# A change to a kernel

A Trainium2 kernel in raw Bass. Each change is traced through the code before it is run; then its result is given, and at the end why.

## The inputs

From the reference program:

~~~python
kernel_name = 'mk_conv_preact_d1_conv_nchw512_05ad7e'
_drawn_inputs = setup_inputs
def setup_inputs(seed: int = 0):
    np.random.seed(seed)
    _w = jnp.asarray
    def _rec_inputs():
        import jax
        import jax.numpy as jnp
        _gk = jax.random.key(seed)
        x = -8.268e-05 + 0.9999 * jax.random.normal(jax.random.fold_in(_gk, 1), (32, 512, 56, 56), jnp.float32)
        return x
    x = _rec_inputs()
    def _L0_conv_setup():
        import jax, jax.numpy as jnp
        import numpy as np
        IN_C = 512
        OUT_C = 512
        S = 1
        EPS = 1e-05
        key = jax.random.key(seed)
        k1, k2 = jax.random.split(key)
        x = jax.random.normal(k1, (32, IN_C, 56, 56), dtype=jnp.float32)
        conv = jax.random.normal(k2, (IN_C + (OUT_C - 1) * S, 1, 1), dtype=jnp.float32)
        gamma = jnp.ones((OUT_C,), dtype=jnp.float32)
        beta = jnp.zeros((OUT_C,), dtype=jnp.float32)
        return {'x': x, 'conv': conv, 'gamma': gamma, 'beta': beta}
    _L0_conv_all = _L0_conv_setup()
    _L0_conv_in = {k: v for k, v in _L0_conv_all.items() if k in ('conv', 'gamma', 'beta', )}
    del _L0_conv_all
    return {
        "x": x,
        "L0_conv_conv": _L0_conv_in["conv"],
        "L0_conv_gamma": _L0_conv_in["gamma"],
        "L0_conv_beta": _L0_conv_in["beta"],
    }
def setup_inputs(seed=0):
    import zlib
    import numpy as np
    out = dict(_drawn_inputs(seed))
    spreads = {'L0_conv_gamma': (1.0, 0.2), 'L0_conv_beta': (0.0, 0.1)}
    factors = {}
    for name, (base, spread) in spreads.items():
        noise = np.random.default_rng([zlib.crc32(name.encode()), seed]).standard_normal(out[name].shape)
        drawn = base * np.exp(spread * noise) if base else spread * noise
        out[name] = jnp.asarray(drawn.astype(out[name].dtype))
    for name, factor in factors.items():
        out[name] = (out[name] * factor).astype(out[name].dtype)
    return out
~~~

## The kernel

This version passes the check below.

~~~python
from contextlib import ExitStack
import numpy as np
import concourse.bass as bass
from concourse import mybir
F32 = mybir.dt.float32
F16 = mybir.dt.float16
ALU = mybir.AluOpType
ACT = mybir.ActivationFunctionType
AX_X = mybir.AxisListType.X
P = 128
GROUPS = 32
GN_EPS = 1e-5
BN_EPS = 1e-5
G_SCALE = 64.0
W_MAX = 1024.0
def conv_block_kernel(nc, x, conv, gamma, beta, group_avg, out):
    B, C, S = x.shape
    CT = C // P
    NCH = 7
    N = S // NCH
    PAIRS = B // 2
    U = 2 * NCH
    WCOLS = (2 * CT - 1) * P
    NBANK = 7
    TAPS = conv.shape[0]
    x_v = x.rearrange("b (t p) s -> b p t s", p=P)
    out_v = out.rearrange("b (t p) s -> b p t s", p=P)
    y_scratch = nc.dram_tensor("y_scratch", (B, C, S), F32, kind="Internal").ap()
    y_v = y_scratch.rearrange("b (t p) s -> b p t s", p=P)
    hankel_src = bass.AP(conv.tensor, 0, [[1, P], [1, WCOLS]])
    conv_rows = bass.AP(conv.tensor, 0, [[0, P], [1, TAPS]])
    with ExitStack() as ctx:
        def sb(name, shape, dt=F32):
            return ctx.enter_context(nc.sbuf_tensor(name, shape, dt))
        def sem(name):
            return ctx.enter_context(nc.semaphore(name))
        xbuf = sb("xbuf", [P, 2, CT, S])
        split = sb("split", [P, 2, 2, CT, N], F16)
        y_sb = sb("y_sb", [P, 2, CT, N])
        hankel = sb("hankel", [P, WCOLS])
        taps = sb("taps", [P, TAPS])
        w_hi = sb("w_hi", [P, WCOLS], F16)
        w_lo = sb("w_lo", [P, WCOLS], F16)
        gavg = sb("gavg", [P, P])
        gam = sb("gam", [P, CT])
        bet = sb("bet", [P, CT])
        w_scale = sb("w_scale", [P, 4])
        x_stats = sb("x_stats", [P, CT, NCH, 6])
        x_mv = sb("x_mv", [P, CT, 2])
        g_mean = sb("g_mean", [P, CT])
        dev = sb("dev", [P, CT])
        dev2 = sb("dev2", [P, CT])
        g_e = sb("g_e", [P, CT])
        g_var = sb("g_var", [P, CT])
        g_std = sb("g_std", [P, CT])
        g_r = sb("g_r", [P, CT])
        g_t = sb("g_t", [P, CT])
        coef = sb("coef", [P, 2, 2, CT])
        y_stats = sb("y_stats", [P, CT, NCH, 6])
        y_mv = sb("y_mv", [P, CT, B, 2])
        y_mv1 = sb("y_mv1", [P, CT, 2])
        fence = sb("fence", [P, 1])
        m_stats = sb("m_stats", [P, CT, 6])
        m_mv = sb("m_mv", [P, CT, 2])
        v_sum = sb("v_sum", [P, CT])
        b_var = sb("b_var", [P, CT])
        b_std = sb("b_std", [P, CT])
        b_r = sb("b_r", [P, CT])
        b_t = sb("b_t", [P, CT])
        bn_a = sb("bn_a", [P, CT])
        bn_b = sb("bn_b", [P, CT])
        banks = [ctx.enter_context(nc.psum_tensor(f"y_ps{i}", [P, 512], F32)) for i in range(NBANK)]
        stat_ps = ctx.enter_context(nc.psum_tensor("stat_ps", [P, 512], F32))
        conv_in = sem("conv_in")
        const_in = sem("const_in")
        x_in = [[sem(f"x_in_{h}_{k}") for k in range(NCH)] for h in range(2)]
        w_ready = sem("w_ready")
        mv_ready = sem("mv_ready")
        gm_ready = sem("gm_ready")
        ge_ready = sem("ge_ready")
        gv_ready = sem("gv_ready")
        var_ready = sem("var_ready")
        std_ready = sem("std_ready")
        coef_ready = sem("coef_ready")
        g_ready = sem("g_ready")
        hi_ready = sem("hi_ready")
        lo_ready = sem("lo_ready")
        y_done = sem("y_done")
        y_moved = sem("y_moved")
        y_counted = sem("y_counted")
        y_out = [sem(f"y_out_{i}") for i in range(2)]
        dve_link = sem("dve_link")
        bvar_ready = sem("bvar_ready")
        bstd_ready = sem("bstd_ready")
        bn_ready = sem("bn_ready")
        xy_in = [sem(f"xy_in_{i}") for i in range(CT)]
        relu_ready = sem("relu_ready")
        sum_ready = sem("sum_ready")
        out_done = [sem(f"out_done_{i}") for i in range(CT)]
        block = ctx.enter_context(nc.Block())
        def cols(k):
            return slice(k * N, (k + 1) * N)
        @block.sync
        def _(sp):
            sp.dma_start(taps[:, :], conv_rows).then_inc(conv_in, 16)
            sp.dma_start(hankel[:, :], hankel_src).then_inc(conv_in, 16)
            sp.dma_start(gavg[:, :], group_avg).then_inc(const_in, 16)
            with nc.allow_non_contiguous_dma(reason="two vectors of 512 values"):
                sp.dma_start(gam[:, :], gamma.rearrange("(t p) -> p t", p=P)).then_inc(const_in, 16)
                sp.dma_start(bet[:, :], beta.rearrange("(t p) -> p t", p=P)).then_inc(const_in, 16)
            def load_x(image, h, k):
                sp.dma_start(xbuf[:, h, :, cols(k)], x_v[image][:, :, cols(k)]).then_inc(x_in[h][k], 16)
            def store_y(image, k, parity, n):
                sp.wait_ge(y_moved, CT * (n + 1))
                sp.dma_start(y_v[image][:, :, cols(k)], y_sb[:, parity]).then_inc(y_out[parity], 16)
            for l in range(U):
                load_x(l // NCH, l // NCH, l % NCH)
            def pair(j, first=False, last=False):
                for l in range(U):
                    h, k = l // NCH, l % NCH
                    n = U * j + l
                    if not (first and l < 2):
                        c = (l - 2) % U
                        store_y(2 * j + (l - 2) // NCH, c % NCH, l % 2, n - 2)
                    if not last:
                        sp.wait_ge(lo_ready, n + 1)
                        load_x(2 * j + 2 + h, h, k)
            pair(0, first=True)
            with sp.Fori(1, PAIRS - 1) as j:
                pair(j)
            pair(PAIRS - 1, last=True)
            for l in range(U - 2, U):
                store_y(B - 1, l % NCH, l % 2, U * (PAIRS - 1) + l)
            for parity in range(2):
                sp.wait_ge(y_out[parity], 16 * (NCH * PAIRS))
            def load_xy(image, ct, first=False):
                if not first:
                    sp.wait_ge(sum_ready, CT * (image - 1) + ct + 1)
                sp.dma_start(xbuf[:, 0, ct], x_v[image][:, ct]).then_inc(xy_in[ct], 16)
                if not first:
                    sp.wait_ge(out_done[ct], 16 * image)
                sp.dma_start(xbuf[:, 1, ct], y_v[image][:, ct]).then_inc(xy_in[ct], 16)
            sp.wait_ge(lo_ready, U * PAIRS)
            for ct in range(CT):
                load_xy(0, ct, first=True)
            with sp.Fori(1, B) as i:
                for ct in range(CT):
                    load_xy(i, ct)
            for ct in range(CT):
                sp.wait_ge(out_done[ct], 16 * B)
        @block.vector
        def _(dve):
            v = nc.vector
            links = [0, 0]
            def link(ins):
                links[1] += 1
                ins.then_inc(dve_link, 1)
                dve.wait_ge(dve_link, links[0] + links[1])
            def count_x(h, k, use):
                dve.wait_ge(x_in[h][k], 16 * use)
                for ct in range(CT):
                    last = v.bn_stats(x_stats[:, ct, k, :], xbuf[:, h, ct, cols(k)])
                return last
            def pass_wait(source):
                v.tensor_copy(fence[:, :], source)
            def channel_moments():
                pass_wait(x_stats[:, 0, NCH - 1, 0:1])
                for ct in range(CT):
                    last = v.bn_aggr(x_mv[:, ct, :], x_stats[:, ct, :, :].rearrange("p k s -> p (k s)"))
                last.then_inc(mv_ready, 1)
            def second_moments(image):
                dve.wait_ge(gm_ready, image + 1)
                link(v.tensor_copy(g_mean[:, :], stat_ps[:, 0:CT]))
                link(v.tensor_tensor(dev[:, :], x_mv[:, :, 0], g_mean[:, :], ALU.subtract))
                link(v.tensor_tensor(dev2[:, :], dev[:, :], dev[:, :], ALU.mult))
                v.tensor_tensor(g_e[:, :], x_mv[:, :, 1], dev2[:, :], ALU.add).then_inc(ge_ready, 1)
            def variance(image):
                dve.wait_ge(gv_ready, image + 1)
                v.tensor_scalar(g_var[:, :], stat_ps[:, CT:2 * CT], GN_EPS, None, ALU.add).then_inc(var_ready, 1)
            def newton(r, t, var, std):
                link(v.reciprocal(r, std))
                link(v.tensor_tensor(t, r, r, ALU.mult))
                link(v.tensor_tensor(t, t, var, ALU.mult))
                link(v.tensor_scalar(t, t, -0.5, 1.5, ALU.mult, ALU.add))
            def coefficients(image, h):
                dve.wait_ge(std_ready, image + 1)
                newton(g_r[:, :], g_t[:, :], g_var[:, :], g_std[:, :])
                link(v.scalar_tensor_tensor(coef[:, h, 0, :], g_r[:, :], G_SCALE, g_t[:, :], ALU.mult, ALU.mult))
                v.scalar_tensor_tensor(coef[:, h, 1, :], g_mean[:, :], -1.0, coef[:, h, 0, :],
                                       ALU.mult, ALU.mult).then_inc(coef_ready, 1)
            def make_lo(h, k, parity, n):
                dve.wait_ge(hi_ready, n + 1)
                v.tensor_tensor(split[:, parity, 1], xbuf[:, h, :, cols(k)], split[:, parity, 0],
                                ALU.subtract).then_inc(lo_ready, 1)
            def count_y(k, parity, n):
                dve.wait_ge(y_moved, CT * (n + 1))
                for ot in range(CT):
                    last = v.bn_stats(y_stats[:, ot, k, :], y_sb[:, parity, ot, :])
                last.then_inc(y_counted, 1)
            def image_moments(image, n):
                dve.wait_ge(y_counted, n + 1)
                pass_wait(y_stats[:, 0, NCH - 1, 0:1])
                for ot in range(CT):
                    last = v.bn_aggr(y_mv1[:, ot, :], y_stats[:, ot, :, :].rearrange("p k s -> p (k s)"))
                link(last)
                return v.tensor_copy(y_mv[:, :, image, :], y_mv1[:, :, :])
            dve.wait_ge(conv_in, 32)
            link(v.tensor_reduce(w_scale[:, 0:1], taps[:, :], AX_X, ALU.max, apply_absolute_value=True))
            link(v.tensor_scalar(w_scale[:, 0:1], w_scale[:, 0:1], 1e-15, 1.0 / W_MAX, ALU.max, ALU.mult))
            link(v.reciprocal(w_scale[:, 1:2], w_scale[:, 0:1]))
            link(v.tensor_scalar(hankel[:, :], hankel[:, :], w_scale[:, 1:2], None, ALU.mult))
            link(v.tensor_copy(w_hi[:, :], hankel[:, :]))
            v.tensor_tensor(w_lo[:, :], hankel[:, :], w_hi[:, :], ALU.subtract).then_inc(w_ready, 1)
            link(v.tensor_scalar(w_scale[:, 3:4], w_scale[:, 1:2], G_SCALE, None, ALU.mult))
            link(v.tensor_tensor(w_scale[:, 2:3], w_scale[:, 3:4], w_scale[:, 3:4], ALU.mult))
            link(v.tensor_scalar(w_scale[:, 2:3], w_scale[:, 2:3], BN_EPS, None, ALU.mult))
            for k in range(NCH):
                last = count_x(0, k, 1)
            link(last)
            channel_moments()
            second_moments(0)
            variance(0)
            coefficients(0, 0)
            links[0], links[1] = links[0] + links[1], 0
            prologue_links = links[0] - 1
            PER_IMAGE = 1 + 3 + 4 + 1 + 1
            def pair(j, first=False, last=False):
                for l in range(U):
                    h, k = l // NCH, l % NCH
                    n = U * j + l
                    image = 2 * j + h
                    if k == 0:
                        links[0], links[1] = prologue_links + PER_IMAGE * image, int(first and h == 0)
                    if not (last and h == 1):
                        use = j + 1 + h
                        for kx in range(2 * k, min(2 * k + 2, NCH)):
                            stats = count_x(1 - h, kx, use)
                        if k == 3:
                            link(stats)
                            channel_moments()
                        if k == 4:
                            second_moments(image + 1)
                        if k == 5:
                            variance(image + 1)
                        if k == 6:
                            coefficients(image + 1, 1 - h)
                            assert links[1] == PER_IMAGE
                    make_lo(h, k, l % 2, n)
                    if not (first and l < 2):
                        count_y((l - 2) % NCH, l % 2, n - 2)
                    if k == 1 and not (first and h == 0):
                        image_moments(image - 1, n - 2)
            pair(0, first=True)
            with dve.Fori(1, PAIRS - 1) as j:
                pair(j)
            pair(PAIRS - 1, last=True)
            for l in range(U - 2, U):
                count_y(l % NCH, l % 2, U * (PAIRS - 1) + l)
            links[0], links[1] = prologue_links + PER_IMAGE * (B - 1) + 1, 0
            link(image_moments(B - 1, U * PAIRS - 1))
            for ot in range(CT):
                last = v.bn_stats(m_stats[:, ot, :], y_mv[:, ot, :, 0])
            link(last)
            for ot in range(CT):
                v.bn_aggr(m_mv[:, ot, :], m_stats[:, ot, :])
            link(v.tensor_reduce(v_sum[:, :], y_mv[:, :, :, 1], AX_X, ALU.add))
            link(v.scalar_tensor_tensor(b_var[:, :], v_sum[:, :], 1.0 / B, m_mv[:, :, 1], ALU.mult, ALU.add))
            v.tensor_scalar(b_var[:, :], b_var[:, :], w_scale[:, 2:3], None, ALU.add).then_inc(bvar_ready, 1)
            dve.wait_ge(bstd_ready, 1)
            newton(b_r[:, :], b_t[:, :], b_var[:, :], b_std[:, :])
            dve.wait_ge(const_in, 48)
            link(v.tensor_tensor(b_r[:, :], b_r[:, :], b_t[:, :], ALU.mult))
            link(v.tensor_tensor(bn_a[:, :], b_r[:, :], gam[:, :], ALU.mult))
            link(v.tensor_tensor(b_t[:, :], m_mv[:, :, 0], bn_a[:, :], ALU.mult))
            v.tensor_tensor(bn_b[:, :], bet[:, :], b_t[:, :], ALU.subtract).then_inc(bn_ready, 1)
            with dve.Fori(0, B) as i:
                for ct in range(CT):
                    dve.wait_ge(relu_ready, CT * i + ct + 1)
                    v.tensor_tensor(xbuf[:, 1, ct], xbuf[:, 1, ct], xbuf[:, 0, ct],
                                    ALU.add).then_inc(sum_ready, 1)
        @block.scalar
        def _(act):
            a = nc.scalar
            def std(image):
                act.wait_ge(var_ready, image + 1)
                a.activation(g_std[:, :], g_var[:, :], ACT.Sqrt).then_inc(std_ready, 1)
            def normalise(h, k, n):
                for ct in range(CT):
                    last = a.activation(xbuf[:, h, ct, cols(k)], xbuf[:, h, ct, cols(k)], ACT.Identity,
                                        bias=coef[:, h, 1, ct:ct + 1], scale=coef[:, h, 0, ct:ct + 1])
                last.then_inc(g_ready, 1)
            def make_hi(h, k, parity, n, free):
                act.wait_ge(g_ready, n + 1)
                if free:
                    act.wait_ge(y_done, CT * (n - 1))
                a.copy(split[:, parity, 0], xbuf[:, h, :, cols(k)]).then_inc(hi_ready, 1)
            def move_y(l, n, turn, reused):
                parity = l % 2
                if reused:
                    act.wait_ge(y_out[parity], 16 * turn)
                    act.wait_ge(y_counted, n - 1)
                for ot in range(CT):
                    act.wait_ge(y_done, CT * n + ot + 1)
                    a.copy(y_sb[:, parity, ot, :], banks[(CT * l + ot) % NBANK][:, 0:N]).then_inc(y_moved, 1)
            std(0)
            def pair(j, first=False, last=False):
                for l in range(U):
                    h, k = l // NCH, l % NCH
                    n = U * j + l
                    if k == 0:
                        act.wait_ge(coef_ready, 2 * j + h + 1)
                    normalise(h, k, n)
                    early = first and l < 2
                    if not early:
                        turn = NCH * j + (l - 2) // 2
                        move_y((l - 2) % U, n - 2, turn, not (first and l < 4))
                    make_hi(h, k, l % 2, n, not early)
                    if k == 5 and not (last and h == 1):
                        std(2 * j + h + 1)
            pair(0, first=True)
            with act.Fori(1, PAIRS - 1) as j:
                pair(j)
            pair(PAIRS - 1, last=True)
            for l in range(U - 2, U):
                move_y(l, U * (PAIRS - 1) + l, NCH * (PAIRS - 1) + l // 2, True)
            act.wait_ge(bvar_ready, 1)
            a.activation(b_std[:, :], b_var[:, :], ACT.Sqrt).then_inc(bstd_ready, 1)
            act.wait_ge(bn_ready, 1)
            def relu(image, ct):
                act.wait_ge(xy_in[ct], 32 * (image + 1))
                a.activation(xbuf[:, 1, ct], xbuf[:, 1, ct], ACT.Relu, bias=bn_b[:, ct:ct + 1],
                             scale=bn_a[:, ct:ct + 1]).then_inc(relu_ready, 1)
            def store(image, ct):
                act.wait_ge(sum_ready, CT * image + ct + 1)
                act.dma_start(out_v[image][:, ct], xbuf[:, 1, ct]).then_inc(out_done[ct], 16)
            relu(0, 0)
            for ct in range(1, CT):
                relu(0, ct)
                store(0, ct - 1)
            with act.Fori(1, B) as i:
                for ct in range(CT):
                    if ct == 0:
                        store(i - 1, CT - 1)
                        relu(i, ct)
                    else:
                        relu(i, ct)
                        store(i, ct - 1)
            store(B - 1, CT - 1)
        @block.tensor
        def _(pe):
            t = nc.tensor
            def group_means(image):
                pe.wait_ge(mv_ready, image + 1)
                t.matmul(stat_ps[:, 0:CT], gavg[:, :], x_mv[:, :, 0], start=True, stop=True).then_inc(gm_ready, 1)
            def group_variances(image):
                pe.wait_ge(ge_ready, image + 1)
                t.matmul(stat_ps[:, CT:2 * CT], gavg[:, :], g_e[:, :], start=True, stop=True).then_inc(gv_ready, 1)
            def products(l, n, first):
                parity = l % 2
                pe.wait_ge(lo_ready, n + 1)
                for ot in range(CT):
                    if not (first and CT * l + ot < NBANK):
                        pe.wait_ge(y_moved, CT * n + ot + 1 - NBANK)
                    ps = banks[(CT * l + ot) % NBANK][:, 0:N]
                    for ct in range(CT):
                        tile = slice((ct + ot) * P, (ct + ot + 1) * P)
                        hi, lo = split[:, parity, 0, ct, :], split[:, parity, 1, ct, :]
                        t.matmul(ps, w_hi[:, tile], hi, start=(ct == 0), stop=False)
                        t.matmul(ps, w_hi[:, tile], lo, start=False, stop=False)
                        mm = t.matmul(ps, w_lo[:, tile], hi, start=False, stop=(ct == CT - 1))
                    mm.then_inc(y_done, 1)
            pe.wait_ge(const_in, 48)
            group_means(0)
            group_variances(0)
            pe.wait_ge(w_ready, 1)
            def pair(j, first=False, last=False):
                for l in range(U):
                    h, k = l // NCH, l % NCH
                    if k == 3 and not (last and h == 1):
                        group_means(2 * j + h + 1)
                    if k == 4 and not (last and h == 1):
                        group_variances(2 * j + h + 1)
                    products(l, U * j + l, first)
            pair(0, first=True)
            with pe.Fori(1, PAIRS - 1) as j:
                pair(j)
            pair(PAIRS - 1, last=True)
def kernel(x, L0_conv_conv, L0_conv_gamma, L0_conv_beta):
    import concourse.bacc as bacc
    from concourse.bass_utils import run_bass_kernel_spmd
    B, C, H, W = x.shape
    members = C // GROUPS
    group_avg = np.kron(np.eye(P // members), np.full((members, members), 1.0 / members)).astype(np.float32)
    arrays = {
        "x": np.ascontiguousarray(x).reshape(B, C, H * W),
        "conv": np.ascontiguousarray(L0_conv_conv).reshape(-1),
        "gamma": np.ascontiguousarray(L0_conv_gamma),
        "beta": np.ascontiguousarray(L0_conv_beta),
        "group_avg": group_avg,
    }
    nc = bacc.Bacc("TRN2", target_bir_lowering=False, num_devices=1)
    aps = [nc.dram_tensor(n, a.shape, F32, kind="ExternalInput").ap() for n, a in arrays.items()]
    out = nc.dram_tensor("out", (B, C, H * W), F32, kind="ExternalOutput").ap()
    conv_block_kernel(nc, *aps, out)
    r = run_bass_kernel_spmd(nc, [arrays], core_ids=[0])
    return r.results[0]["out"].reshape(B, C, H, W)
~~~

## The check

Each version is built for the chip and then run in the instruction-level simulator with its race detector on. The run must end, and the outputs must be finite and agree with the reference within bounds. A version can fail by a data race, a semaphore race, a deadlock, NaN or inf, wrong values, a read of memory that it has not written, or a refusal by the build. The simulator fills memory that was never written with NaN and refuses most reads of bytes that still belong to an earlier tile.

## Change 1, to the kernel above

~~~diff
--- before.py
+++ after.py
@@ -13,6 +13,8 @@
 BN_EPS = 1e-5
 G_SCALE = 64.0
 W_MAX = 1024.0
+SPILLED = (3, 6, 10, 13)
+STORE_LAG = 4
 def conv_block_kernel(nc, x, conv, gamma, beta, group_avg, out):
     B, C, S = x.shape
     CT = C // P
@@ -23,10 +25,24 @@
     WCOLS = (2 * CT - 1) * P
     NBANK = 7
     TAPS = conv.shape[0]
-    x_v = x.rearrange("b (t p) s -> b p t s", p=P)
-    out_v = out.rearrange("b (t p) s -> b p t s", p=P)
-    y_scratch = nc.dram_tensor("y_scratch", (B, C, S), F32, kind="Internal").ap()
-    y_v = y_scratch.rearrange("b (t p) s -> b p t s", p=P)
+    NSP = len(SPILLED)
+    FORMED = [l for l in range(U) if l not in SPILLED]
+    NF = len(FORMED)
+    assert NF % 2 == 0 and FORMED[:2] == [0, 1]
+    RESULTS = []
+    for l in range(U):
+        if l in SPILLED:
+            RESULTS.append((l, 0))
+        else:
+            r = FORMED.index(l) - 2
+            RESULTS.append((FORMED[r], 0) if r >= 0 else (FORMED[r + NF], -1))
+    PLACE = {l: q + (U if offset else 0) for q, (l, offset) in enumerate(RESULTS)}
+    RELEASE = [PLACE[FORMED[r - 2]] + 1 - 2 - (U if r < 2 else 0) for r in range(NF)]
+    pairs = "(j h) (t p) s -> j h p t s"
+    x_v = x.rearrange(pairs, h=2, p=P)
+    out_v = out.rearrange(pairs, h=2, p=P)
+    y_scratch = nc.dram_tensor("y_scratch", (PAIRS, NSP, P, CT * N), F32, kind="Internal").ap()
+    y_v = y_scratch.rearrange("j i p (t s) -> j i p t s", t=CT)
     hankel_src = bass.AP(conv.tensor, 0, [[1, P], [1, WCOLS]])
     conv_rows = bass.AP(conv.tensor, 0, [[0, P], [1, TAPS]])
     with ExitStack() as ctx:
@@ -36,7 +52,9 @@
             return ctx.enter_context(nc.semaphore(name))
         xbuf = sb("xbuf", [P, 2, CT, S])
         split = sb("split", [P, 2, 2, CT, N], F16)
-        y_sb = sb("y_sb", [P, 2, CT, N])
+        y_sb = sb("y_sb", [P, NSP, CT, N])
+        g2 = sb("g2", [P, 2, CT, N])
+        r2 = sb("r2", [P, 2, CT, N])
         hankel = sb("hankel", [P, WCOLS])
         taps = sb("taps", [P, TAPS])
         w_hi = sb("w_hi", [P, WCOLS], F16)
@@ -56,6 +74,7 @@
         g_r = sb("g_r", [P, CT])
         g_t = sb("g_t", [P, CT])
         coef = sb("coef", [P, 2, 2, CT])
+        coef_all = sb("coef_all", [P, B, 2, CT])
         y_stats = sb("y_stats", [P, CT, NCH, 6])
         y_mv = sb("y_mv", [P, CT, B, 2])
         y_mv1 = sb("y_mv1", [P, CT, 2])
@@ -71,6 +90,7 @@
         bn_b = sb("bn_b", [P, CT])
         banks = [ctx.enter_context(nc.psum_tensor(f"y_ps{i}", [P, 512], F32)) for i in range(NBANK)]
         stat_ps = ctx.enter_context(nc.psum_tensor("stat_ps", [P, 512], F32))
+        banks2 = banks + [stat_ps]
         conv_in = sem("conv_in")
         const_in = sem("const_in")
         x_in = [[sem(f"x_in_{h}_{k}") for k in range(NCH)] for h in range(2)]
@@ -88,15 +108,21 @@
         y_done = sem("y_done")
         y_moved = sem("y_moved")
         y_counted = sem("y_counted")
-        y_out = [sem(f"y_out_{i}") for i in range(2)]
+        y_out = [sem(f"y_out_{i}") for i in range(NSP)]
         dve_link = sem("dve_link")
         bvar_ready = sem("bvar_ready")
         bstd_ready = sem("bstd_ready")
         bn_ready = sem("bn_ready")
-        xy_in = [sem(f"xy_in_{i}") for i in range(CT)]
+        y_back = [sem(f"y_back_{i}") for i in range(NSP)]
+        coef2_ready = sem("coef2_ready")
+        g2_ready = sem("g2_ready")
+        hi2_ready = sem("hi2_ready")
+        lo2_ready = sem("lo2_ready")
+        y2_done = sem("y2_done")
         relu_ready = sem("relu_ready")
+        spill_link = sem("spill_link")
         sum_ready = sem("sum_ready")
-        out_done = [sem(f"out_done_{i}") for i in range(CT)]
+        out_done = [sem(f"out_done_{i}") for i in range(U)]
         block = ctx.enter_context(nc.Block())
         def cols(k):
             return slice(k * N, (k + 1) * N)
@@ -108,46 +134,69 @@
             with nc.allow_non_contiguous_dma(reason="two vectors of 512 values"):
                 sp.dma_start(gam[:, :], gamma.rearrange("(t p) -> p t", p=P)).then_inc(const_in, 16)
                 sp.dma_start(bet[:, :], beta.rearrange("(t p) -> p t", p=P)).then_inc(const_in, 16)
-            def load_x(image, h, k):
-                sp.dma_start(xbuf[:, h, :, cols(k)], x_v[image][:, :, cols(k)]).then_inc(x_in[h][k], 16)
-            def store_y(image, k, parity, n):
-                sp.wait_ge(y_moved, CT * (n + 1))
-                sp.dma_start(y_v[image][:, :, cols(k)], y_sb[:, parity]).then_inc(y_out[parity], 16)
+            def at(view, i, base):
+                return view[base] if type(i) is int else view[base:][i]
+            def chunk(view, i, base, l):
+                return at(view, i, base)[l // NCH][:, :, cols(l % NCH)]
+            def load_x(i, base, l):
+                h, k = l // NCH, l % NCH
+                sp.dma_start(xbuf[:, h, :, cols(k)], chunk(x_v, i, base, l)).then_inc(x_in[h][k], 16)
+            def store_y(i, base, l):
+                slot = SPILLED.index(l)
+                sp.wait_ge(y_moved, CT * (NSP * (i + base) + slot + 1))
+                sp.dma_start(at(y_v, i, base)[slot], y_sb[:, slot]).then_inc(y_out[slot], 16)
             for l in range(U):
-                load_x(l // NCH, l // NCH, l % NCH)
-            def pair(j, first=False, last=False):
+                load_x(0, 0, l)
+            def pair(i, base, first=False, last=False):
                 for l in range(U):
-                    h, k = l // NCH, l % NCH
-                    n = U * j + l
-                    if not (first and l < 2):
-                        c = (l - 2) % U
-                        store_y(2 * j + (l - 2) // NCH, c % NCH, l % 2, n - 2)
-                    if not last:
-                        sp.wait_ge(lo_ready, n + 1)
-                        load_x(2 * j + 2 + h, h, k)
-            pair(0, first=True)
-            with sp.Fori(1, PAIRS - 1) as j:
-                pair(j)
-            pair(PAIRS - 1, last=True)
+                    lagged = (l - 2) % U
+                    if lagged in SPILLED and not (first and l < 2):
+                        store_y(i, base + (l - 2) // U, lagged)
+                    sp.wait_ge(lo_ready, U * (i + base) + l + 1)
+                    load_x(i, 0 if last else base + 1, l)
+            pair(0, 0, first=True)
+            with sp.Fori(0, PAIRS - 2) as i:
+                pair(i, 1)
+            pair(0, PAIRS - 1, last=True)
             for l in range(U - 2, U):
-                store_y(B - 1, l % NCH, l % 2, U * (PAIRS - 1) + l)
-            for parity in range(2):
-                sp.wait_ge(y_out[parity], 16 * (NCH * PAIRS))
-            def load_xy(image, ct, first=False):
-                if not first:
-                    sp.wait_ge(sum_ready, CT * (image - 1) + ct + 1)
-                sp.dma_start(xbuf[:, 0, ct], x_v[image][:, ct]).then_inc(xy_in[ct], 16)
-                if not first:
-                    sp.wait_ge(out_done[ct], 16 * image)
-                sp.dma_start(xbuf[:, 1, ct], y_v[image][:, ct]).then_inc(xy_in[ct], 16)
-            sp.wait_ge(lo_ready, U * PAIRS)
-            for ct in range(CT):
-                load_xy(0, ct, first=True)
-            with sp.Fori(1, B) as i:
-                for ct in range(CT):
-                    load_xy(i, ct)
-            for ct in range(CT):
-                sp.wait_ge(out_done[ct], 16 * B)
+                if l in SPILLED:
+                    store_y(0, PAIRS - 1, l)
+            def load_y(i, base, slot):
+                sp.dma_start(y_sb[:, slot], at(y_v, i, base)[slot]).then_inc(y_back[slot], 16)
+            for slot in range(NSP):
+                sp.wait_ge(y_out[slot], 16 * PAIRS)
+                sp.wait_ge(y_counted, CT * (U * (PAIRS - 1) + SPILLED[slot] + 1))
+                load_y(0, 0, slot)
+            def store_out(i, base, q):
+                l, offset = RESULTS[q]
+                sp.wait_ge(sum_ready, U * (i + base) - 2 + q + 1)
+                sp.dma_start(chunk(out_v, i, base + offset, l),
+                             xbuf[:, l // NCH, :, cols(l % NCH)]).then_inc(out_done[l], 16)
+            def reload_x(i, base, l):
+                sp.wait_ge(out_done[l], 16 * (i + base))
+                load_x(i, base, l)
+            def pair2(i, base, first=False, last=False):
+                for q in range(U):
+                    if first and q < 2:
+                        continue
+                    store_out(i, base, q)
+                    if RESULTS[q][0] in SPILLED and not last:
+                        load_y(i, base + 1, SPILLED.index(RESULTS[q][0]))
+                    if q >= STORE_LAG and not (first and q < STORE_LAG + 2):
+                        l, offset = RESULTS[q - STORE_LAG]
+                        if not (last and offset == 0):
+                            reload_x(i, base + offset + 1, l)
+                    if q < STORE_LAG and not first:
+                        l, offset = RESULTS[q - STORE_LAG + U]
+                        reload_x(i, base + offset, l)
+            pair2(0, 0, first=True)
+            with sp.Fori(0, PAIRS - 2) as i:
+                pair2(i, 1)
+            pair2(0, PAIRS - 1, last=True)
+            for q in range(2):
+                store_out(0, PAIRS, q)
+            for l in range(U):
+                sp.wait_ge(out_done[l], 16 * PAIRS)
         @block.vector
         def _(dve):
             v = nc.vector
@@ -186,19 +235,26 @@
                 dve.wait_ge(std_ready, image + 1)
                 newton(g_r[:, :], g_t[:, :], g_var[:, :], g_std[:, :])
                 link(v.scalar_tensor_tensor(coef[:, h, 0, :], g_r[:, :], G_SCALE, g_t[:, :], ALU.mult, ALU.mult))
-                v.scalar_tensor_tensor(coef[:, h, 1, :], g_mean[:, :], -1.0, coef[:, h, 0, :],
-                                       ALU.mult, ALU.mult).then_inc(coef_ready, 1)
+                link(v.scalar_tensor_tensor(coef[:, h, 1, :], g_mean[:, :], -1.0, coef[:, h, 0, :],
+                                            ALU.mult, ALU.mult))
+                v.tensor_copy(coef_all[:, image], coef[:, h]).then_inc(coef_ready, 1)
             def make_lo(h, k, parity, n):
                 dve.wait_ge(hi_ready, n + 1)
                 v.tensor_tensor(split[:, parity, 1], xbuf[:, h, :, cols(k)], split[:, parity, 0],
                                 ALU.subtract).then_inc(lo_ready, 1)
-            def count_y(k, parity, n):
-                dve.wait_ge(y_moved, CT * (n + 1))
+            def count_y(j, l):
                 for ot in range(CT):
-                    last = v.bn_stats(y_stats[:, ot, k, :], y_sb[:, parity, ot, :])
-                last.then_inc(y_counted, 1)
+                    block = CT * l + ot
+                    if l in SPILLED:
+                        slot = SPILLED.index(l)
+                        dve.wait_ge(y_moved, CT * (NSP * j + slot) + ot + 1)
+                        source = y_sb[:, slot, ot, :]
+                    else:
+                        dve.wait_ge(y_done, CT * U * j + block + 1)
+                        source = banks[block % NBANK][:, 0:N]
+                    v.bn_stats(y_stats[:, ot, l % NCH, :], source).then_inc(y_counted, 1)
             def image_moments(image, n):
-                dve.wait_ge(y_counted, n + 1)
+                dve.wait_ge(y_counted, CT * (n + 1))
                 pass_wait(y_stats[:, 0, NCH - 1, 0:1])
                 for ot in range(CT):
                     last = v.bn_aggr(y_mv1[:, ot, :], y_stats[:, ot, :, :].rearrange("p k s -> p (k s)"))
@@ -223,7 +279,7 @@
             coefficients(0, 0)
             links[0], links[1] = links[0] + links[1], 0
             prologue_links = links[0] - 1
-            PER_IMAGE = 1 + 3 + 4 + 1 + 1
+            PER_IMAGE = 1 + 3 + 4 + 2 + 1
             def pair(j, first=False, last=False):
                 for l in range(U):
                     h, k = l // NCH, l % NCH
@@ -245,9 +301,9 @@
                         if k == 6:
                             coefficients(image + 1, 1 - h)
                             assert links[1] == PER_IMAGE
+                    if not (first and l < 2):
+                        count_y(j + (l - 2) // U, (l - 2) % U)
                     make_lo(h, k, l % 2, n)
-                    if not (first and l < 2):
-                        count_y((l - 2) % NCH, l % 2, n - 2)
                     if k == 1 and not (first and h == 0):
                         image_moments(image - 1, n - 2)
             pair(0, first=True)
@@ -255,7 +311,7 @@
                 pair(j)
             pair(PAIRS - 1, last=True)
             for l in range(U - 2, U):
-                count_y(l % NCH, l % 2, U * (PAIRS - 1) + l)
+                count_y(PAIRS - 1, l)
             links[0], links[1] = prologue_links + PER_IMAGE * (B - 1) + 1, 0
             link(image_moments(B - 1, U * PAIRS - 1))
             for ot in range(CT):
@@ -266,18 +322,52 @@
             link(v.tensor_reduce(v_sum[:, :], y_mv[:, :, :, 1], AX_X, ALU.add))
             link(v.scalar_tensor_tensor(b_var[:, :], v_sum[:, :], 1.0 / B, m_mv[:, :, 1], ALU.mult, ALU.add))
             v.tensor_scalar(b_var[:, :], b_var[:, :], w_scale[:, 2:3], None, ALU.add).then_inc(bvar_ready, 1)
-            dve.wait_ge(bstd_ready, 1)
-            newton(b_r[:, :], b_t[:, :], b_var[:, :], b_std[:, :])
-            dve.wait_ge(const_in, 48)
-            link(v.tensor_tensor(b_r[:, :], b_r[:, :], b_t[:, :], ALU.mult))
-            link(v.tensor_tensor(bn_a[:, :], b_r[:, :], gam[:, :], ALU.mult))
-            link(v.tensor_tensor(b_t[:, :], m_mv[:, :, 0], bn_a[:, :], ALU.mult))
-            v.tensor_tensor(bn_b[:, :], bet[:, :], b_t[:, :], ALU.subtract).then_inc(bn_ready, 1)
-            with dve.Fori(0, B) as i:
+            def batch_coefficients():
+                dve.wait_ge(bstd_ready, 1)
+                newton(b_r[:, :], b_t[:, :], b_var[:, :], b_std[:, :])
+                dve.wait_ge(const_in, 48)
+                link(v.tensor_tensor(b_r[:, :], b_r[:, :], b_t[:, :], ALU.mult))
+                link(v.tensor_tensor(bn_a[:, :], b_r[:, :], gam[:, :], ALU.mult))
+                link(v.tensor_tensor(b_t[:, :], m_mv[:, :, 0], bn_a[:, :], ALU.mult))
+                link(v.tensor_tensor(bn_b[:, :], bet[:, :], b_t[:, :], ALU.subtract))
+                v.tensor_copy(fence[:, :], bn_b[:, 0:1]).then_inc(bn_ready, 1)
+            def make_lo2(r, parity):
+                dve.wait_ge(hi2_ready, r + 1)
+                v.tensor_tensor(split[:, parity, 1], g2[:, parity], split[:, parity, 0],
+                                ALU.subtract).then_inc(lo2_ready, 1)
+            def add_formed(j, l):
+                h, k, r = l // NCH, l % NCH, FORMED.index(l)
+                dve.wait_ge(relu_ready, CT * (NF * j + r + 1))
+                v.tensor_tensor(xbuf[:, h, :, cols(k)], xbuf[:, h, :, cols(k)], r2[:, r % 2],
+                                ALU.add).then_inc(sum_ready, 1)
+            def add_spilled(j, l):
+                h, k, slot = l // NCH, l % NCH, SPILLED.index(l)
+                dve.wait_ge(y_back[slot], 16 * (j + 1))
                 for ct in range(CT):
-                    dve.wait_ge(relu_ready, CT * i + ct + 1)
-                    v.tensor_tensor(xbuf[:, 1, ct], xbuf[:, 1, ct], xbuf[:, 0, ct],
-                                    ALU.add).then_inc(sum_ready, 1)
+                    last = v.tensor_scalar(y_sb[:, slot, ct, :], y_sb[:, slot, ct, :], bn_a[:, ct:ct + 1],
+                                           bn_b[:, ct:ct + 1], ALU.mult, ALU.add)
+                last.then_inc(spill_link, 1)
+                dve.wait_ge(spill_link, NSP * j + slot + 1)
+                dve.wait_ge(x_in[h][k], 16 * (PAIRS + j + 1))
+                v.scalar_tensor_tensor(xbuf[:, h, :, cols(k)], y_sb[:, slot], 0.0, xbuf[:, h, :, cols(k)],
+                                       ALU.max, ALU.add).then_inc(sum_ready, 1)
+            def pair2(j, first=False):
+                for l in range(U):
+                    done, offset = RESULTS[l]
+                    if l in SPILLED:
+                        add_spilled(j, l)
+                        continue
+                    r = FORMED.index(l)
+                    if not (first and r < 2):
+                        add_formed(j + offset, done)
+                    make_lo2(NF * j + r, r % 2)
+                    if first and r == 0:
+                        batch_coefficients()
+            pair2(0, first=True)
+            with dve.Fori(1, PAIRS) as j:
+                pair2(j)
+            for l in FORMED[-2:]:
+                add_formed(PAIRS - 1, l)
         @block.scalar
         def _(act):
             a = nc.scalar
@@ -294,14 +384,15 @@
                 if free:
                     act.wait_ge(y_done, CT * (n - 1))
                 a.copy(split[:, parity, 0], xbuf[:, h, :, cols(k)]).then_inc(hi_ready, 1)
-            def move_y(l, n, turn, reused):
-                parity = l % 2
+            def move_y(j, l, reused):
+                slot = SPILLED.index(l)
                 if reused:
-                    act.wait_ge(y_out[parity], 16 * turn)
-                    act.wait_ge(y_counted, n - 1)
+                    act.wait_ge(y_out[slot], 16 * j)
+                    act.wait_ge(y_counted, CT * (U * (j - 1) + l + 1))
                 for ot in range(CT):
-                    act.wait_ge(y_done, CT * n + ot + 1)
-                    a.copy(y_sb[:, parity, ot, :], banks[(CT * l + ot) % NBANK][:, 0:N]).then_inc(y_moved, 1)
+                    block = CT * l + ot
+                    act.wait_ge(y_done, CT * U * j + block + 1)
+                    a.copy(y_sb[:, slot, ot, :], banks[block % NBANK][:, 0:N]).then_inc(y_moved, 1)
             std(0)
             def pair(j, first=False, last=False):
                 for l in range(U):
@@ -311,9 +402,8 @@
                         act.wait_ge(coef_ready, 2 * j + h + 1)
                     normalise(h, k, n)
                     early = first and l < 2
-                    if not early:
-                        turn = NCH * j + (l - 2) // 2
-                        move_y((l - 2) % U, n - 2, turn, not (first and l < 4))
+                    if (l - 2) % U in SPILLED and not early:
+                        move_y(j + (l - 2) // U, (l - 2) % U, not (first and l >= 2))
                     make_hi(h, k, l % 2, n, not early)
                     if k == 5 and not (last and h == 1):
                         std(2 * j + h + 1)
@@ -322,30 +412,57 @@
                 pair(j)
             pair(PAIRS - 1, last=True)
             for l in range(U - 2, U):
-                move_y(l, U * (PAIRS - 1) + l, NCH * (PAIRS - 1) + l // 2, True)
-            act.wait_ge(bvar_ready, 1)
-            a.activation(b_std[:, :], b_var[:, :], ACT.Sqrt).then_inc(bstd_ready, 1)
-            act.wait_ge(bn_ready, 1)
-            def relu(image, ct):
-                act.wait_ge(xy_in[ct], 32 * (image + 1))
-                a.activation(xbuf[:, 1, ct], xbuf[:, 1, ct], ACT.Relu, bias=bn_b[:, ct:ct + 1],
-                             scale=bn_a[:, ct:ct + 1]).then_inc(relu_ready, 1)
-            def store(image, ct):
-                act.wait_ge(sum_ready, CT * image + ct + 1)
-                act.dma_start(out_v[image][:, ct], xbuf[:, 1, ct]).then_inc(out_done[ct], 16)
-            relu(0, 0)
-            for ct in range(1, CT):
-                relu(0, ct)
-                store(0, ct - 1)
-            with act.Fori(1, B) as i:
+                if l in SPILLED:
+                    move_y(PAIRS - 1, l, True)
+            def fetch_coefficients(image, h):
+                a.copy(coef[:, h], coef_all[:, image]).then_inc(coef2_ready, 1)
+            def normalise2(j, l):
+                h, k, r = l // NCH, l % NCH, FORMED.index(l)
+                act.wait_ge(x_in[h][k], 16 * (PAIRS + j + 1))
                 for ct in range(CT):
-                    if ct == 0:
-                        store(i - 1, CT - 1)
-                        relu(i, ct)
-                    else:
-                        relu(i, ct)
-                        store(i, ct - 1)
-            store(B - 1, CT - 1)
+                    last = a.activation(g2[:, r % 2, ct, :], xbuf[:, h, ct, cols(k)], ACT.Identity,
+                                        bias=coef[:, h, 1, ct:ct + 1], scale=coef[:, h, 0, ct:ct + 1])
+                last.then_inc(g2_ready, 1)
+            def make_hi2(n, parity, early):
+                act.wait_ge(g2_ready, n + 1)
+                if not early:
+                    act.wait_ge(y2_done, CT * (n - 1))
+                a.copy(split[:, parity, 0], g2[:, parity]).then_inc(hi2_ready, 1)
+            def relu(j, l, early):
+                r = FORMED.index(l)
+                n = NF * j + r
+                if not early:
+                    act.wait_ge(sum_ready, U * j + RELEASE[r])
+                for ot in range(CT):
+                    block = CT * r + ot
+                    act.wait_ge(y2_done, CT * n + ot + 1)
+                    a.activation(r2[:, r % 2, ot, :], banks2[block % len(banks2)][:, 0:N], ACT.Relu,
+                                 bias=bn_b[:, ot:ot + 1], scale=bn_a[:, ot:ot + 1]).then_inc(relu_ready, 1)
+            def pair2(j, first=False):
+                for l in FORMED:
+                    h, r = l // NCH, FORMED.index(l)
+                    if r == 0 or FORMED[r - 1] // NCH != h:
+                        fetch_coefficients(2 * j + h, h)
+                        act.wait_ge(coef2_ready, 2 * j + h + 1)
+                    n = NF * j + r
+                    if not (first and r < 2):
+                        act.wait_ge(lo2_ready, n - 1)
+                    normalise2(j, l)
+                    if first and r == 2:
+                        act.wait_ge(bn_ready, 1)
+                    if not (first and r < 2):
+                        done, offset = RESULTS[l]
+                        relu(j + offset, done, first and r < 4)
+                    make_hi2(n, r % 2, first and r < 2)
+                    if first and r == 0:
+                        act.wait_ge(bvar_ready, 1)
+                        a.activation(b_std[:, :], b_var[:, :], ACT.Sqrt).then_inc(bstd_ready, 1)
+            act.wait_ge(y_done, CT * U * PAIRS)
+            pair2(0, first=True)
+            with act.Fori(1, PAIRS) as j:
+                pair2(j)
+            for l in FORMED[-2:]:
+                relu(PAIRS - 1, l, False)
         @block.tensor
         def _(pe):
             t = nc.tensor
@@ -355,20 +472,33 @@
             def group_variances(image):
                 pe.wait_ge(ge_ready, image + 1)
                 t.matmul(stat_ps[:, CT:2 * CT], gavg[:, :], g_e[:, :], start=True, stop=True).then_inc(gv_ready, 1)
-            def products(l, n, first):
-                parity = l % 2
+            def form(ps, parity, ot):
+                for ct in range(CT):
+                    tile = slice((ct + ot) * P, (ct + ot + 1) * P)
+                    hi, lo = split[:, parity, 0, ct, :], split[:, parity, 1, ct, :]
+                    t.matmul(ps, w_hi[:, tile], hi, start=(ct == 0), stop=False)
+                    t.matmul(ps, w_hi[:, tile], lo, start=False, stop=False)
+                    last = t.matmul(ps, w_lo[:, tile], hi, start=False, stop=(ct == CT - 1))
+                return last
+            def products(j, l, first):
+                parity, n = l % 2, U * j + l
                 pe.wait_ge(lo_ready, n + 1)
                 for ot in range(CT):
-                    if not (first and CT * l + ot < NBANK):
-                        pe.wait_ge(y_moved, CT * n + ot + 1 - NBANK)
-                    ps = banks[(CT * l + ot) % NBANK][:, 0:N]
-                    for ct in range(CT):
-                        tile = slice((ct + ot) * P, (ct + ot + 1) * P)
-                        hi, lo = split[:, parity, 0, ct, :], split[:, parity, 1, ct, :]
-                        t.matmul(ps, w_hi[:, tile], hi, start=(ct == 0), stop=False)
-                        t.matmul(ps, w_hi[:, tile], lo, start=False, stop=False)
-                        mm = t.matmul(ps, w_lo[:, tile], hi, start=False, stop=(ct == CT - 1))
-                    mm.then_inc(y_done, 1)
+                    block = CT * l + ot
+                    if not (first and block < NBANK):
+                        old, turn = (block - NBANK) % (CT * U), j + (block - NBANK) // (CT * U)
+                        if old // CT in SPILLED:
+                            pe.wait_ge(y_moved, CT * (NSP * turn + SPILLED.index(old // CT)) + old % CT + 1)
+                        else:
+                            pe.wait_ge(y_counted, CT * U * turn + old + 1)
+                    form(banks[block % NBANK][:, 0:N], parity, ot).then_inc(y_done, 1)
+            def products2(r, n, early):
+                pe.wait_ge(lo2_ready, n + 1)
+                for ot in range(CT):
+                    block = CT * r + ot
+                    if not (early and block < len(banks2)):
+                        pe.wait_ge(relu_ready, CT * n + ot + 1 - len(banks2))
+                    form(banks2[block % len(banks2)][:, 0:N], r % 2, ot).then_inc(y2_done, 1)
             pe.wait_ge(const_in, 48)
             group_means(0)
             group_variances(0)
@@ -380,11 +510,19 @@
                         group_means(2 * j + h + 1)
                     if k == 4 and not (last and h == 1):
                         group_variances(2 * j + h + 1)
-                    products(l, U * j + l, first)
+                    products(j, l, first)
             pair(0, first=True)
             with pe.Fori(1, PAIRS - 1) as j:
                 pair(j)
             pair(PAIRS - 1, last=True)
+            pe.wait_ge(y_counted, CT * U * PAIRS)
+            pe.wait_ge(y_moved, CT * NSP * PAIRS)
+            def pair2(j, first=False):
+                for r in range(NF):
+                    products2(r, NF * j + r, first)
+            pair2(0, first=True)
+            with pe.Fori(1, PAIRS) as j:
+                pair2(j)
 def kernel(x, L0_conv_conv, L0_conv_gamma, L0_conv_beta):
     import concourse.bacc as bacc
     from concourse.bass_utils import run_bass_kernel_spmd
~~~

### Trace

1. The hunks, in order.
 - Constants `SPILLED`, `STORE_LAG`; tables `FORMED`, `RESULTS`, `PLACE`, `RELEASE`; paired DRAM views; a smaller `y_scratch`.
 - SBUF: `y_sb` with four slots; new `g2`, `r2`, `coef_all`. PSUM: `banks2` adds `stat_ps`.
 - Semaphores: `y_out`, `y_back` (4 each), `out_done` (14), `coef2/g2/hi2/lo2_ready`, `y2_done`, `spill_link`.
 - SP: spilled chunks only are stored; x pair 0 is loaded again; a second pass of stores and reloads.
 - DVE: `coef_all` copy, `count_y` from PSUM, `PER_IMAGE`, second-pass adds.
 - ACT: `move_y` for spilled chunks, then normalise, split and relu again.
 - PE: bank release by `y_counted` or `y_moved`; `products2`.

2. Tables. `FORMED` = 0,1,2,4,5,7,8,9,11,12, so NF = 10. Results by position: (11,-1),(12,-1),0,3,1,2,6,4,5,7,10,8,9,13. `PLACE` gives 0→2, 1→4, 2→5, 11→14, 12→15. `RELEASE` starts -1, 0, 1, 3, 4. Pair 0 skips two positions, so after position q of pair j the sum count is 14j+q-1. For r=2 the previous user of that `r2` slot is chunk 0, position 2, count 1 = `RELEASE[2]`. For r=0 it is chunk 11 of the previous pair, count 14j-1. These match.

3. Space. `xbuf` 100352, `split` 14336, `y_sb` 28672, `g2` and `r2` 28672, weights and taps about 11260 bytes; small tiles add a few KiB. About 188000 of roughly 212990 bytes, which fits. PSUM remains eight banks, and about 64 semaphores are named.

4. Does DVE's `link` count still hold? Per image: 1 for stats, 3, newton 4, two in `coefficients`, 1 for image moments: 11 = `1 + 3 + 4 + 2 + 1`. Image 0 begins with `int(True)` for the moments it lacks. At the tail, T+31*10+31 = T+341, and the formula gives T-1+341+1. Equal.

5. First-pass banks. Formed block b: DVE waits `y_done`, reads the bank, increments `y_counted`, and PE's block b+7 waits `CT * U * turn + old + 1`. DVE increments once for every block, spilled ones included, in block order. Spilled blocks are read by ACT alone and PE waits `y_moved`; block 19 has old = 12, chunk 3, value 1. With j=1, block 0, old = 49 on turn 0, chunk 12, value 50. So no two engines meet in a bank, which is what the Trainium skill's PSUM page demands per bank and quadrant.

6. Can the new order, `count_y` before `make_lo`, stall? DVE step l waits for chunk l-2. Its last block needs old block 4(l-3), counted at DVE step l-1. At step 4 `second_moments` needs PE past chunk 2, whose old block 4 is counted at step 3, after `mv_ready`. At step 5 PE must finish chunk 3, needing block 8, counted at step 4. ACT's step 5 moves chunk 3 before `make_hi`, while DVE waits on that move before `make_lo(5)`; the move needs only PE. Steps 10 to 12 repeat this pattern. No cycle.

7. `y_sb` reuse. `move_y` waits `y_out[slot]` at 16j and `y_counted` through the previous pair's same chunk. Pair 1, l=1 moves chunk 13 of pair 0: both waits evaluate to 0, and the slot is fresh. SP stores after `y_moved`: 4*(4j+slot+1). Before the second pass it waits 16*16 on every `y_out` and the last count, so scratch reads follow all writes; this satisfies the DMA page's rule of waiting for the earlier DMA's full semaphore.

8. Coefficients. The second write to `coef` is linked before the copy into `coef_all`, whose increment is `coef_ready`. ACT has waited for 32 of those before overwriting `coef`. Its own earlier readers have completed through `g_ready` or `g2_ready` waits, and `coef2_ready` (2j+h+1) precedes the next use.

9. x in the second pass. Each x semaphore has 16 first-pass loads plus the reload of pair 0 in the last pair, so 16*17 is right for j=0. That reload waits `lo_ready`, after normalise, hi and lo on the chunk. DVE's `add_formed` gets x through ACT's wait and `relu_ready`; `add_spilled` waits directly. Both use raw x, as the residual requires.

10. Reload schedule. Pair 0, q=6 reloads position 2, chunk 0, after `out_done[0]` = 16. Positions 10 to 13 are reloaded at the next pair's q=0 to 3 with wait 16(i+base); positions 0 and 1 (chunks 11, 12) at q=4 and 5. Pair 15 therefore gets 10, 8, 9, 13, 11, 12 in its own body. Chunk 8 is needed at DVE position 8, yet its load needs only sum position 1. Chunk 11 needs position 4. No circular wait. Final waits are 223 and 224; 12+15*14+2 = 224.

11. The start of pass two. ACT waits all `y_done`, makes hi for r=0, then waits `bvar_ready`; DVE already sent that before waiting `hi2_ready`. DVE makes lo 0 and only then waits `bstd_ready`, which ACT sends next. At r=2 ACT waits `lo2_ready` 1 and `bn_ready`, and relus chunk 0; DVE's add of 0 and lo 2 follow. The `fence` copy follows the linked `bn_b`, so both vectors are complete.

12. Rotation in steady state. `g2` slots wait `lo2_ready` n-1; hi waits `y2_done` 4(n-1). PE waits `relu_ready` 4n+ot-7, the block eight before, and 40 blocks per pair keep bank numbering stable. ACT's relu of `FORMED[r-2]` waits for the add of `FORMED[r-4]`, which DVE performs after ACT's relu of that chunk, two rounds earlier. `stat_ps` joins only after all `y_counted`, beyond its last DVE reads.

13. Spilled arithmetic: `tensor_scalar` with two fp32 pointers, then `spill_link` 4j+slot+1, then max with 0.0 plus x. This equals relu then add. The next `load_y` waits for that sum. Operands all start at partition 0, and DVE may read PSUM once in `bn_stats`. No illegal form appears.

14. Weighing. The riskiest access is the `xbuf` reload under in-place sums; `sp.wait_ge(out_done[l], 16 * (i + base))`, after a store that waited `sum_ready`, closes it. Bank reuse closes on `y_counted`/`y_moved`. No failure was found; the remaining doubt is a builder limit. The forecast is a pass.

Verdict before the run: it passes the check (chance of passing: 88 in 100).

### Result

The version passed the check.

## Why change 1 passed

A near version failed with a data race:

~~~text
RaceCondition: Single-core race (core 0)
WRITE(y_sb) without proper synchronization with prior op READ(y_sb) which is DVE instruction #2752, but this WRITE is only synchronized with DVE instructions through #2748. The current op is SDMA packets on HWDGE queue of SP (qSPDynamicHW) engines 0,1,2,3,4,5,6,7,8,9,10,11,12,13,14,15 (#310 on engine 0).
Prior Instruction I-1773 : DVE BNStats wait:S[y_moved]>=253 out=[dt.float32@y_stats_set+36:[[168, 128], [1, 6]]] in=[dt.float32@y_sb_set+5376:[[7168, 128], [1, 448]]]  update:S[y_counted]++1
[cut]
~~~

From that version to this one:

~~~diff
--- before.py
+++ after.py
@@ -166,4 +166,5 @@
             for slot in range(NSP):
                 sp.wait_ge(y_out[slot], 16 * PAIRS)
+                sp.wait_ge(y_counted, CT * (U * (PAIRS - 1) + SPILLED[slot] + 1))
                 load_y(0, 0, slot)
             def store_out(i, base, q):
~~~

The near version broke at the turn from pass one to pass two. `load_y` refills a `y_sb` slot that ACT wrote, SP stored and DVE counted. `y_out[slot]` at 16 * PAIRS = 256 proves the stores out of the slot are finished. It does not cover DVE's last `count_y` of the slot, which reads it independently of the store.

The near version lacks only `sp.wait_ge(y_counted, CT * (U * (PAIRS - 1) + SPILLED[slot] + 1))`. Its message names a BNStats waiting for `y_moved` >= 253 and reading `y_sb_set+5376`. 253 is 4*(4*15+3)+1, and 5376 is 3*4*448, so this is pair 15, chunk 13, slot 3, block 0. The writer is a DMA on SP's queue: by the code it is `load_y(0, 0, 3)`, the only refill of slot 3 with no `sum_ready` wait ahead of it.

Slots 0 to 2 were covered by SP's `lo_ready` waits, because DVE counts chunks 3, 6 and 10 before later `make_lo` calls. Chunk 13 of the last pair is counted in the tail, after the last `make_lo`. The added wait asks for 4*(210+14) = 896 for slot 3, the total of all counts. It is incremented by the reading `bn_stats` itself.

The rule comes from the message: a write must be ordered behind the earlier read. Later refills follow `store_out`'s `sum_ready` wait.

On a chip. No chip run of this version is shown, and a pass in the simulator leaves that open.

The trace in hindsight. Step 7 names the deciding wait, as "the last count", but uses it only for "scratch reads follow all writes"; DVE's read of `y_sb` against the refill is never stated. Step 14 ranks the `xbuf` reload first, while the near version broke at `y_sb`.

Step 7, "waits 16*16 on every `y_out` and the last count, so scratch reads follow all writes": waits and loads alternate by slot. The counts are 856, 868, 884 and 896, and only slot 3 awaits the last; slot 0's load may start before slot 3's final store, already issued, has finished. Each load follows its own slot's writes.

Step 6, "the move needs only PE": from pair 1 on, `move_y` also waits `y_out[slot]` and `y_counted` of the previous pair; no cycle follows.

The result settles the builder doubt of step 14.

To carry over. When a DMA refills a buffer that one engine wrote and another read beside the store, check that the refill waits on that reader as well as on the store, above all for the last slot, whose read comes after the last semaphore that covered the others.
